# A change to a kernel

A Trainium2 kernel in raw Bass. Each change is traced through the code before it is run; then its result is given, and at the end why.

## The inputs

The reference program's inputs, by name, type and shape:

~~~text
L0_attn_x: float32 [1, 2048, 512]
L0_attn_Win: float32 [64, 512]
L0_attn_bin: float32 [64]
L0_attn_ln1_w: float32 [4, 64]
L0_attn_ln1_b: float32 [4, 64]
L0_attn_phz_re: float32 [4, 64]
L0_attn_phz_im: float32 [4, 64]
L0_attn_lc_re: float32 [4, 64]
L0_attn_lc_im: float32 [4, 64]
L0_attn_sc_lin: float32 [4, 64]
L0_attn_ln2_w: float32 [4, 64]
L0_attn_ln2_b: float32 [4, 64]
L0_attn_W1: float32 [4, 256, 64]
L0_attn_b1: float32 [4, 256]
L0_attn_W2: float32 [4, 64, 256]
L0_attn_b2: float32 [4, 64]
L0_attn_lnl_w: float32 [64]
L0_attn_lnl_b: float32 [64]
L0_attn_Wout: float32 [512, 64]
L0_attn_bout: float32 [512]
L0_ffn_codebook: float32 [8192, 8]
L0_ffn_idx_gate: int32 [1376, 64]
L0_ffn_idx_up: int32 [1376, 64]
L0_ffn_idx_down: int32 [512, 172]
~~~

## The kernel

This version passes the check below. Parts that the changes do not touch are left out, as marked.

~~~python
from contextlib import ExitStack
import numpy as np
import concourse.bass as bass
from concourse import mybir
F32 = mybir.dt.float32
F32R = mybir.dt.float32r
I32 = mybir.dt.int32
U16 = mybir.dt.uint16
ALU = mybir.AluOpType
ACT = mybir.ActivationFunctionType
P = 128
EPS = 1e-5
TINY = 1e-30
LN1_W, LN1_B, SC_LIN, LN2_W, LN2_B, B2, PHZ_RE, PHZ_IM, LC_RE, LC_IM, B1 = range(11)
PER_LAYER = 12
COS_C, SIN_C, DECAY, STATE0, B1P = 12, 13, 14, 15, 16
LAYER_COLS = 18
def build(nc, a, out):
    L, D = a["L0_attn_ln1_w"].shape
    T, V = a["L0_attn_x"].shape[1:]
    FF = a["L0_attn_W1"].shape[1]
    CB, CS = a["L0_ffn_codebook"].shape
    INNER = a["L0_ffn_idx_gate"].shape[0]
    C = 512
    NC = T // C
    NT = T // P
    TPC = C // P
    KT = V // P
    FK = FF // P
    FULL = INNER // P
    REST = INNER - FULL * P
    JG = V // CS
    JD = P // CS
    JH = JG // 2
    JP = JG + JH
    GROUPS = JP // JD
    QUADS = JP // 4
    TILES = FULL + 1
    PICKED = TILES - 1
    LOW = 512
    LT = LOW // P
    HIGH = CB // LOW
    SHARES = (6, 4)
    TURN_DOWN = (10, 5)
    FIRST_DOWN = 7
    AHEAD = 4
    NL = L * PER_LAYER
    LNL_W, LNL_B, BIN, ROWS = NL, NL + 1, NL + 2, NL + 3
    x_in = a["L0_attn_x"][0].rearrange("(t p) v -> p t v", p=P)
    y_out = out[0].rearrange("(t p) v -> p t v", p=P)
    ctx = ExitStack()
    attn_ctx = ExitStack()
    parts = nc.dram_tensor("index_parts", (PICKED, 2, JP, P), U16).ap()
    with ctx:
        def sb(name, shape, dt=F32, where=ctx):
            return where.enter_context(nc.sbuf_tensor(name, shape, dt))
        def sem(name):
            return ctx.enter_context(nc.semaphore(name))
        bank = [ctx.enter_context(nc.psum_tensor(f"bank{i}", [P, 512], F32)) for i in range(8)]
# ... lines 60 to 63 left out
        stage_down = [sb(f"stage_down{b}", [P, KT, P]) for b in range(2)]
        idx_gate = [sb(f"idx_gate{b}", [P, JH], I32) for b in range(2)]
        idx_down = [sb(f"idx_down{b}", [P, KT, JD], I32) for b in range(2)]
        stage_more = sb("stage_more", [P, JP * CS])
        idx_more = sb("idx_more", [P, JP], I32)
        stats = sb("stats", [P, NT, 6])
        mv = sb("mv", [P, NT, 2])
        rstd = sb("rstd", [P, NT])
        shift = sb("shift", [P, NT])
        eps = sb("eps", [P, 1])
        book = [sb(f"book{p}", [P, LT, CS * HIGH], F32R) for p in range(2)]
        adder = sb("adder", [P, 2 * P - CS], F32R)
        low_of = sb("low_of", [P, LT])
        high_of = sb("high_of", [P, 1])
        with attn_ctx:
            def at(name, shape, dt=F32):
                return sb(name, shape, dt, attn_ctx)
# ... lines 81 to 89 left out
            adder_in = at("adder_in", [P, 2 * P - CS])
            iota_low = at("iota_low", [P, LT], I32)
            iota_m = at("iota_m", [P, 1], I32)
            parts_t = at("parts_t", [JP, PICKED, 2, P], U16)
            rows = at("rows", [ROWS, P])
            cols = at("cols", [P, L, LAYER_COLS])
            last_cols = at("last_cols", [P, 3])
# ... lines 97 to 119 left out
            wint = at("wint", [P, KT, D])
            bout_row = at("bout_row", [1, V])
        xt, tabq, tmp = ff, g, xn
        high_f, low_f = (b[:, :, :].rearrange("p c n -> p (c n)")[:, 0:PICKED * JP] for b in (sq, rs))
        high_i, low_i = (b[:, :, :].bitcast(I32).rearrange("p c n -> p (c n)")[:, 0:PICKED * JP] for b in (sq, rs))
        picked_idx = high_i.rearrange("p (k j) -> p k j", k=PICKED)
        x1t_lo = sb("x1t_lo", [P, KT, T], F32R)
        wg = [sb(f"wg{b}", [P, 2, KT, P], F32R) for b in range(2)]
        wu = [sb(f"wu{b}", [P, 2, KT, P], F32R) for b in range(2)]
# ... lines 129 to 134 left out
        bc = [sb(f"bc{b}", [P, 2, 4 * P], U16) for b in range(4)]
# ... lines 136 to 143 left out
            stage_claimed spread_claimed rows_claimed lay_kept turn_begun turned_back stats_made""".split()
        s = {n: sem(n) for n in sem_names}
        ROW_DMAS = 10 + FK + 3
        block = ctx.enter_context(nc.Block())
        @block.sync
        def _(sp):
            ig, iu = a["L0_ffn_idx_gate"], a["L0_ffn_idx_up"]
            idn = a["L0_ffn_idx_down"].rearrange("(q p) j -> p q j", p=P)
            last = FULL * P
            def gate_index(b, k, waited):
                if waited is not None:
                    sp.wait_ge(s[f"gate_in{b}"], waited * (16 * JH))
                    sp.sem_inc(s["rows_claimed"], 1)
                sp.dma_start(idx_gate[b][:, :], ig[bass.ds(k * P, P), JH:JG]).then_inc(s[f"gate_index_in{b}"], 16)
            def down_index(b, k, waited):
                if waited is not None:
                    sp.wait_ge(s[f"down_in{b}"], waited * (16 * KT * JD))
                    sp.sem_inc(s["rows_claimed"], 1)
                sp.dma_start(idx_down[b][:, :, :], idn[:, :, bass.ds(k * JD, JD)]).then_inc(s[f"down_index_in{b}"], 16)
            def spread_parts(n, slots):
                for slot in slots:
                    sp.wait_ge(s["chosen_made"], n * QUADS + slot - 3 + AHEAD)
                    sp.sem_inc(s["spread_claimed"], 1)
                    src = parts[bass.ds(n, 1), :, 4 * slot:4 * slot + 4, :].rearrange("o m j p -> o m (j p)").to_broadcast([P, 2, 4 * P])
                    sp.dma_start(bc[slot % 4][:, :, :], src).then_inc(s[f"bc_in{slot % 4}"], 16)
            sp.dma_start(idx_more[:, 0:JG], iu[0:P, :]).then_inc(s["idx_more_in"], 16)
            sp.dma_start(idx_more[:, JG:JP], ig[0:P, 0:JH]).then_inc(s["idx_more_in"], 16)
            per_layer = ["L0_attn_ln1_w", "L0_attn_ln1_b", "L0_attn_sc_lin", "L0_attn_ln2_w", "L0_attn_ln2_b", "L0_attn_b2",
                         "L0_attn_phz_re", "L0_attn_phz_im", "L0_attn_lc_re", "L0_attn_lc_im"]
            for n, name in enumerate(per_layer):
                sp.dma_start(rows[n:NL:PER_LAYER, :].rearrange("l (o d) -> l o d", o=2),
                             a[name].rearrange("l (o d) -> l o d", o=1).to_broadcast([L, 2, D])).then_inc(s["rows_in"], 16)
            for k in range(FK):
                sp.dma_start(rows[B1 + k:NL:PER_LAYER, :], a["L0_attn_b1"][:, k * P:(k + 1) * P]).then_inc(s["rows_in"], 16)
            for n, name in ((LNL_W, "L0_attn_lnl_w"), (LNL_B, "L0_attn_lnl_b"), (BIN, "L0_attn_bin")):
                sp.dma_start(rows[n:n + 1, :].rearrange("r (o d) -> r o d", o=2),
                             a[name].rearrange("(r o d) -> r o d", r=1, o=1).to_broadcast([1, 2, D])).then_inc(s["rows_in"], 16)
            sp.dma_start(picked_idx[:, 0:PICKED - 1, 0:JG], iu[P:last, :].rearrange("(k p) j -> p k j", p=P)).then_inc(s["idx_in"], 16)
            sp.dma_start(picked_idx[:, 0:PICKED - 1, JG:JP], ig[P:last, 0:JH].rearrange("(k p) j -> p k j", p=P)).then_inc(s["idx_in"], 16)
            for b in range(2):
                gate_index(b, b, None)
                down_index(b, b, None)
            sp.wait_ge(s["idx_cleared"], 1)
            sp.dma_start(picked_idx[0:REST, PICKED - 1, 0:JG], iu[last:INNER, :]).then_inc(s["idx_in"], 16)
            sp.dma_start(picked_idx[0:REST, PICKED - 1, JG:JP], ig[last:INNER, 0:JH]).then_inc(s["idx_in"], 16)
            for half in range(2):
                sp.dma_start(book_in[:, 8 * half:8 * half + 8, :, :],
                             a["L0_ffn_codebook"][half * CB // 2:(half + 1) * CB // 2, :].rearrange("(h k p) e -> p h k e", k=LT, p=P)
                             ).then_inc(s["book_in"], 16)
            for k in range(PICKED):
                sp.wait_ge(s["parts_kept"], k + 1)
                sp.dma_start(parts[k].rearrange("m j p -> j m p"), parts_t[:, k, :, :]).then_inc(s["parts_out"], 16)
            sp.wait_ge(s["parts_out"], 16 * PICKED)
            sp.wait_ge(s["x1_lo"], NT)
            with sp.Fori(0, FULL // 2 - 1) as i:
                for b in range(2):
                    turned = TURN_DOWN[b] + 5
                    spread_parts(2 * i + b, range(4))
# ... lines 202 to 205 left out
            spread_parts(PICKED - 2, range(4))
            sp.wait_ge(s["gate_in0"], (FULL // 2) * (16 * JH))
            sp.dma_start(idx_gate[0][0:REST, :], ig[last:INNER, JH:JG]).then_inc(s["gate_index_in0"], 16)
            spread_parts(PICKED - 2, range(4, TURN_DOWN[0] + 5))
            sp.wait_ge(s["down_in0"], (FULL // 2) * (16 * KT * JD))
            sp.dma_start(idx_down[0][:, :, 0:REST // CS], idn[:, :, FULL * JD:]).then_inc(s["down_index_in0"], 16)
            spread_parts(PICKED - 2, range(TURN_DOWN[0] + 5, QUADS))
            spread_parts(PICKED - 1, range(QUADS))
# ... lines 214 to 218 left out
        def _(pool):
            pool.memset(ident[:, :], 0.0).then_inc(s["consts_made"], 1)
            pool.memset(perm[:, :], 0.0).then_inc(s["consts_made"], 1)
            pool.memset(dup_ident[:, :], 0.0).then_inc(s["consts_made"], 1)
            pool.wait_ge(s["consts_made"], 3)
            pool.affine_select(out=ident[:, :], in_=ident[:, :], compare_op=ALU.not_equal, fill=1.0, base=0,
                               pattern=[[-1, P]], channel_multiplier=1).then_inc(s["masks_made"], 1)
            for base, m in ((-D, perm), (D, perm), (0, dup_ident), (-D, dup_ident)):
                if base == D or (base == -D and m is dup_ident):
                    pool.wait_ge(s["masks_made"], 2 if m is perm else 4)
                pool.affine_select(out=m[:, :], in_=m[:, :], compare_op=ALU.not_equal, fill=1.0, base=base,
                                   pattern=[[-1, m.shape[1]]], channel_multiplier=1).then_inc(s["masks_made"], 1)
            pool.memset(adder_in[:, :], 0.0).then_inc(s["consts_made"], 1)
            pool.wait_ge(s["consts_made"], 4)
            block8 = adder_in[:, P - CS:P]
            pool.memset(block8, 1.0).then_inc(s["consts_made"], 1)
            pool.iota(iota_low[:, :], pattern=[[P, LT]], base=0, channel_multiplier=1).then_inc(s["iotas_made"], 1)
            pool.iota(iota_m[:, :], pattern=[[0, 1]], base=0, channel_multiplier=1).then_inc(s["iotas_made"], 1)
            pool.wait_ge(s["consts_made"], 5)
            pool.affine_select(out=block8, in_=block8, compare_op=ALU.is_ge, fill=0.0, base=0,
                               pattern=[[-HIGH, CS]], channel_multiplier=1).then_inc(s["masks_made"], 1)
            pool.wait_ge(s["masks_made"], 6)
            pool.affine_select(out=block8, in_=block8, compare_op=ALU.is_ge, fill=0.0, base=HIGH - 1,
                               pattern=[[HIGH, CS]], channel_multiplier=-1).then_inc(s["masks_made"], 1)
            def gather(dst, idx, sm):
                pool.indirect_dma_start(dst, None, a["L0_ffn_codebook"],
                                        bass.IndirectOffsetOnAxis(ap=idx, axis=0)).then_inc(sm, 16)
            def gather_gate(b, n):
                for j in range(JH):
                    gather(stage_gate[b][0:n, j * CS:(j + 1) * CS], idx_gate[b][0:n, j:j + 1], s[f"gate_in{b}"])
            def gather_down(b, jd):
                for q in range(KT):
                    for j in range(jd):
                        gather(stage_down[b][:, q, j * CS:(j + 1) * CS], idx_down[b][:, q, j:j + 1], s[f"down_in{b}"])
            def may_gather(index_in, arrived, turned):
                pool.wait_ge(s[index_in], arrived)
                pool.wait_ge(s["turned_stage"], turned)
                pool.sem_inc(s["stage_claimed"], 1)
            pool.wait_ge(s["idx_more_in"], 32)
            for j in range(JP):
                gather(stage_more[:, j * CS:(j + 1) * CS], idx_more[:, j:j + 1], s["more_in"])
            with pool.Fori(0, FULL // 2) as i:
                for b in range(2):
                    k = 2 * i + b
                    k = 2 * i + b
                    may_gather(f"gate_index_in{b}", i * 16 + 16, 2 * k - 3 + AHEAD)
                    gather_gate(b, P)
                    may_gather(f"down_index_in{b}", i * 16 + 16, 2 * k - 2 + AHEAD)
                    gather_down(b, JD)
            may_gather("gate_index_in0", (FULL // 2) * 16 + 16, 2 * FULL - 3 + AHEAD)
            gather_gate(0, REST)
            may_gather("down_index_in0", (FULL // 2) * 16 + 16, 2 * FULL - 2 + AHEAD)
            gather_down(0, REST // CS)
        @block.scalar
        def _(act):
            for c in range(NC):
                act.dma_start(x[:, c * TPC:(c + 1) * TPC, :], x_in[:, c * TPC:(c + 1) * TPC, :]).then_inc(s[f"x_in{c}"], 16)
            act.dma_start(win_in[:, :], a["L0_attn_Win"]).then_inc(s["w_in"], 16)
            act.dma_start(w1_in[:, :, :], a["L0_attn_W1"].rearrange("l (k p) d -> p (l k) d", p=P)).then_inc(s["w_in"], 16)
            act.dma_start(w2_in[:, :, :], a["L0_attn_W2"].rearrange("l d f -> d l f")).then_inc(s["w_in"], 16)
            act.dma_start(wout_in[:, :, :], a["L0_attn_Wout"].rearrange("(k p) d -> p k d", p=P)).then_inc(s["w_in"], 16)
            act.dma_start(bout_row[:, :], a["L0_attn_bout"].rearrange("(o v) -> o v", o=1)).then_inc(s["bout_in"], 16)
            def keep_x(t):
                act.wait_ge(s["turned_x"], t + 1)
                c = t // TPC
                if c >= 2:
                    act.wait_ge(s["h_sum"], c - 1)
                act.activation(xt[:, c % 2 * 2:c % 2 * 2 + 2, :, (t % TPC) * P:(t % TPC + 1) * P],
                               bank[4 + t % 4][:, :].rearrange("p (a b n) -> p a b n", a=2, b=2), ACT.Copy).then_inc(s["x_kept"], 1)
            def keep_h(c):
                act.wait_ge(s["h_sum"], c + 1)
                act.activation(h[:, c * C:(c + 1) * C], bank[c][0:D, :], ACT.Identity, bias=last_cols[0:D, 2:3]).then_inc(s["h_made"], 1)
# ... lines 291 to 296 left out
            act.wait_ge(s["mag_made"], 1)
            act.activation(cols[:, :, DECAY], small[:, 9, :], ACT.Tanh).then_inc(s["phase_tanh"], 1)
            act.wait_ge(s["cols_made"], 1)
            keep_h(0)
            for c in range(2, NC):
                for t in range(c * TPC, (c + 1) * TPC):
                    keep_x(t)
                keep_h(c - 1)
            keep_h(NC - 1)
            for k in range(PICKED):
                act.wait_ge(s["parts_turned"], k + 1)
                act.activation(parts_t[:, k, :, :], bank[4 + k % 4][0:JP, 0:2 * P].rearrange("j (m p) -> j m p", m=2),
                               ACT.Copy).then_inc(s["parts_kept"], 1)
            def root(dst, src):
                return act.activation(dst, src, ACT.Abs_reciprocal_sqrt, bias=eps[0:dst.shape[0], :])
            act.wait_ge(s["eps_made"], 1)
            with act.Fori(0, L) as l:
                act.wait_ge(s["h_made"], l * NC + NC)
                act.wait_ge(s["w_kept"], 5)
                act.activation(w1t[:, :], w1t_all[:, bass.ds(l, 1), :].rearrange("d o f -> d (o f)"), ACT.Copy).then_inc(s["w_copied"], 1)
                act.activation(w2t[:, :, :].rearrange("p k d -> p (k d)"),
                               w2t_all[:, bass.ds(l, 1), :, :].rearrange("p o k d -> p (o k d)"), ACT.Copy).then_inc(s["w_copied"], 1)
                for c in range(NC):
                    act.wait_ge(s["centred"], l * 2 * NC + c + 1)
                    act.activation(sq[:, c, :], bank[c][:, :], ACT.Square).then_inc(s["squared"], 1)
                for c in range(NC):
                    act.wait_ge(s["averaged"], l * 2 * NC + c + 1)
# ... lines 324 to 346 left out
            def keep_x1(t):
                act.wait_ge(s["x1_turned"], t + 1)
                act.activation(x1t_hi[:, :, t * P:(t + 1) * P], bank[4 + t % 4][:, :].rearrange("p (k n) -> p k n", k=KT),
                               ACT.Copy).then_inc(s["x1_hi"], 1)
            def normalize(t, shifted, signal):
                act.wait_ge(s["shift_made"], shifted)
                act.activation(x[:, t, :], x[:, t, :], ACT.Identity, bias=shift[:, t:t + 1], scale=rstd[:, t:t + 1]).then_inc(s[signal], 1)
# ... lines 354 to 359 left out
                if t >= 2:
                    keep_x1(t - 2)
            def keep_picked(b, n, g):
                act.wait_ge(s["summed"], n * QUADS + 4 * g + 4 + AHEAD)
                w, q = (wu[b], g) if g < KT else (wg[b], g - KT)
                act.activation(w[:, :, q, :], bank[3][:, 0:2 * P].rearrange("p (m n) -> p m n", m=2), ACT.Copy).then_inc(s["picked_kept"], 1)
            def gate_hi(b, k, n):
                act.wait_ge(s["turned_stage"], 2 * k + 1 + AHEAD)
                act.activation(wg[b][:, 0, 2:KT, 0:n], bank[0][:, 0:2 * P].rearrange("p (k n) -> p k n", k=2)[:, :, 0:n],
                               ACT.Copy).then_inc(s["w_hi"], 1)
            def down_hi(b, k, n):
                act.wait_ge(s["turned_stage"], 2 * k + 2 + AHEAD)
                act.activation(wd[b][0:n, 0, :], bank[2][0:n, :], ACT.Copy).then_inc(s["w_hi"], 1)
            def silu(b, k, n, c):
                act.wait_ge(s["gate_made"], NC * k + c + 1)
                act.wait_ge(s["act_lo_made"], NC * k + c - 1 + AHEAD)
                act.activation(prod[0:n, c % 2, :], bank[0][0:n, :], ACT.Silu).then_inc(s["gate_silu"], 1)
            def product_hi(b, k, n, c):
                act.wait_ge(s["product"], NC * k + c + 1 + AHEAD)
                act.activation(act_hi[0:n, b, c * C:(c + 1) * C], prod[0:n, c % 2, :], ACT.Copy).then_inc(s["act_hi_made"], 1)
            act.sem_inc(s["picked_kept"], AHEAD)
            act.sem_inc(s["gate_silu"], AHEAD)
            act.wait_ge(s["more_turned"], 1)
            act.activation(wu[0][:, 0, :, :], bank[1][:, :].rearrange("p (k n) -> p k n", k=KT), ACT.Copy).then_inc(s["more_hi"], 1)
            act.wait_ge(s["more_turned"], 2)
            act.activation(wg[0][:, 0, 0:2, :], bank[3][:, 0:2 * P].rearrange("p (k n) -> p k n", k=2), ACT.Copy).then_inc(s["more_hi"], 1)
            with act.Fori(0, FULL // 2) as i:
                for b in range(2):
                    k = 2 * i + b
# ... lines 389 to 402 left out
            def out_roots(c):
                act.wait_ge(s["aggregated"], NT + (c + 1) * TPC)
                tiles = slice(c * TPC, (c + 1) * TPC)
                root(rstd[:, tiles], mv[:, tiles, 1:2].rearrange("p t o -> p (t o)")).then_inc(s["rstd_made"], 1)
# ... lines 407 to 420 left out
        def _(pe):
            def mm(dst, lhs, rhs, start=True, stop=True):
                return pe.matmul(dst, lhs, rhs, start=start, stop=stop)
# ... lines 424 to 427 left out
            def turn_x(t):
                if t % TPC == 0:
                    pe.wait_ge(s[f"x_in{t // TPC}"], 16)
                if t >= 4:
                    pe.wait_ge(s["x_kept"], t - 3)
                for k in range(KT):
                    last = pe.transpose(bank[4 + t % 4][:, k * P:(k + 1) * P], x[:, t, k * P:(k + 1) * P], ident[:, :])
                last.then_inc(s["turned_x"], 1)
            def h_in(c):
                pe.wait_ge(s["x_kept"], (c + 1) * TPC)
                if c == 0:
                    pe.wait_ge(s["w_kept"], 5)
                    pe.wait_ge(s["b1_made"], 1)
                for k in range(KT):
                    last = mm(bank[c][0:D, :], wint[:, k, :], xt[:, c % 2 * 2 + k // 2, k % 2, :], k == 0, k == KT - 1)
                last.then_inc(s["h_sum"], 1)
# ... lines 444 to 474 left out
            pe.wait_ge(s["bout_made"], 1)
            h_in(NC - 1)
            pe.wait_ge(s["idx_split"], 1)
            for k in range(PICKED):
                if k < 4:
                    pe.wait_ge(s["x_kept"], NT)
                else:
                    pe.wait_ge(s["parts_kept"], k - 3)
                for m, part in enumerate((low_f, high_f)):
                    last = pe.transpose(bank[4 + k % 4][0:JP, m * P:(m + 1) * P], part[:, k * JP:(k + 1) * JP], ident[:, :])
                last.then_inc(s["parts_turned"], 1)
            pe.wait_ge(s["parts_kept"], PICKED)
            pe.wait_ge(s["means_made"], 3)
            pe.wait_ge(s["h_made"], NC)
            with pe.Fori(0, L) as l:
# ... lines 490 to 492 left out
                for c in range(NC):
                    pe.wait_ge(s["squared"], l * 2 * NC + c + 1)
                    mm(bank[4 + c][:, :], mean_p[:, :], sq[:, c, :]).then_inc(s["averaged"], 1)
                pe.wait_ge(s["layer_cols"], l + 1)
                for c in range(NC):
# ... lines 498 to 525 left out
            def turn_x1(t):
                pe.wait_ge(s["x1_made"], t + 1)
                if t >= 4:
                    pe.wait_ge(s["x1_lo"], t - 3)
                for k in range(KT):
                    last = pe.transpose(bank[4 + t % 4][:, k * P:(k + 1) * P], x[:, t, k * P:(k + 1) * P], ident[:, :])
                last.then_inc(s["x1_turned"], 1)
            pe.wait_ge(s["last_normed"], NC)
            for t in range(NT + 3):
# ... lines 535 to 538 left out
                if t >= 3:
                    turn_x1(t - 3)
            def exact3(dst, w, v, start, stop):
                mm(dst, w[0], v[0], start, False)
                mm(dst, w[0], v[1], False, False)
                return mm(dst, w[1], v[0], False, stop)
            def candidates(n, slot):
                pe.wait_ge(s["one_hot_made"], n * QUADS + slot + 1)
                pe.wait_ge(s["chosen_made"], n * QUADS + slot - 1 + AHEAD)
                for m in range(2):
                    for q in range(LT):
                        last = mm(bank[4 + 2 * (slot % 2) + m][:, :], book[m][:, q, :], one_hot[slot % 2][:, q, :], q == 0, q == LT - 1)
                last.then_inc(s["candidates"], 1)
            def add_up(n, slot):
                pe.wait_ge(s["chosen_made"], n * QUADS + slot + 1 + AHEAD)
                if slot % 4 == 0:
                    pe.wait_ge(s["picked_kept"], n * GROUPS + slot // 4 + AHEAD)
                for jj in range(4):
                    j = slot % 4 * 4 + jj
                    last = mm(bank[3][:, 0:2 * P].rearrange("p (m n) -> p m n", m=2), adder[:, P - CS - CS * j:2 * P - CS - CS * j],
                              chosen[slot % 2][:, :, jj * P:(jj + 1) * P], j == 0, j == JD - 1)
                last.then_inc(s["summed"], 1)
            def turn_gate(b, i, k, n):
                pe.wait_ge(s["gate_silu"], NC * k + AHEAD)
                pe.wait_ge(s[f"gate_in{b}"], i * (16 * JH) + 16 * JH)
                for q in range(2):
                    last = pe.transpose(bank[0][:, q * P:q * P + n], stage_gate[b][0:n, q * P:(q + 1) * P], ident[0:n, 0:n])
                last.then_inc(s["turned_stage"], 1)
            def turn_down(b, i, n):
                if b == 0:
                    pe.wait_ge(s["down_added"], NT * i + AHEAD)
                pe.wait_ge(s[f"down_in{b}"], i * (16 * KT * JD) + 16 * KT * (n // CS))
                for q in range(KT):
                    last = pe.transpose(bank[2][0:n, q * P:(q + 1) * P], stage_down[b][:, q, 0:n], ident[:, :])
                last.then_inc(s["turned_stage"], 1)
# ... lines 574 to 602 left out
                last.then_inc(s["down_made"], 1)
            pe.wait_ge(s["x1_hi"], NT)
            pe.wait_ge(s["x1_lo"], NT)
            pe.sem_inc(s["candidates"], AHEAD)
            pe.sem_inc(s["summed"], AHEAD)
            pe.wait_ge(s["more_in"], 16 * JP)
            for dst, first, count in ((1, 0, KT), (3, KT, 2)):
                for q in range(count):
                    last = pe.transpose(bank[dst][:, q * P:(q + 1) * P], stage_more[:, (first + q) * P:(first + q + 1) * P], ident[:, :])
                last.then_inc(s["more_turned"], 1)
            pe.wait_ge(s["more_hi"], 2)
            pe.wait_ge(s["more_lo"], 2)
            with pe.Fori(0, FULL // 2) as i:
                for b in range(2):
# ... lines 617 to 641 left out
        def _(v):
            chained = [0]
            def link(ins):
                chained[0] += 1
                ins.then_inc(s["link"], 1)
                v.wait_ge(s["link"], chained[0])
            def tt(o, x0, x1, op):
                return v.tensor_tensor(o, x0, x1, op)
            v.sem_inc(s["act_lo_made"], AHEAD)
            v.sem_inc(s["product"], AHEAD)
            v.sem_inc(s["down_added"], AHEAD)
            v.memset(picked_idx[REST:P, PICKED - 1, :], 0).then_inc(s["idx_cleared"], 1)
            v.memset(eps[:, :], EPS).then_inc(s["eps_made"], 1)
            v.memset(mean_p[:, :], 1.0 / P).then_inc(s["means_made"], 1)
            v.memset(mean_d[:, :], 1.0 / D).then_inc(s["means_made"], 1)
            v.memset(hn[D:D + 1, :], 1.0)
# ... lines 658 to 662 left out
            link(v.memset(tabq[D:P, :, 0:1], 1.0))
            v.wait_ge(s["masks_made"], 5)
            v.tensor_scalar(centre[:, 0:D], ident[0:D, 0:D], -1.0 / D, None, ALU.add)
            v.tensor_scalar(centre[:, D:P], ident[0:D, 0:D], -1.0 / D, None, ALU.add).then_inc(s["means_made"], 1)
            v.wait_ge(s["turned_w"], 1)
            v.tensor_copy(cols[:, :, 0:PER_LAYER], bank[0][:, 0:NL].rearrange("p (l k) -> p l k", l=L))
# ... lines 669 to 671 left out
            S = [small[:, n, :] for n in range(12)]
# ... lines 673 to 684 left out
            v.tensor_tensor(S[0], S[5], S[5], ALU.mult)
            link(tt(S[1], S[6], S[6], ALU.mult))
            tt(S[7], S[0], S[1], ALU.add).then_inc(s["q_made"], 1)
            v.wait_ge(s["idx_in"], 64)
            link(v.tensor_scalar(low_i, high_i, LOW - 1, None, ALU.bitwise_and))
            v.tensor_copy(low_f, low_i)
            link(v.tensor_scalar(high_i, high_i, LOW.bit_length() - 1, None, ALU.logical_shift_right))
            v.tensor_copy(high_f, high_i).then_inc(s["idx_split"], 1)
            v.wait_ge(s["turned_w"], 2)
            v.tensor_copy(w1t_all[:, 0:2, :].rearrange("d l f -> d (l f)"), bank[1][0:D, :]).then_inc(s["w_kept"], 1)
# ... lines 695 to 705 left out
            def unit(k, x0, y0):
                tt(S[0], x0, x0, ALU.mult)
                link(tt(S[1], y0, y0, ALU.mult))
                link(tt(S[4], S[0], S[1], ALU.add))
                link(v.tensor_scalar(S[0], S[4], -0.5, 1.5, ALU.mult, ALU.add))
                tt(cosp[:, :, k], x0, S[0], ALU.mult)
                link(tt(sinp[:, :, k], y0, S[0], ALU.mult))
# ... lines 713 to 742 left out
            tt(S[0], cols[:, :, LC_RE], tab[:, :, 1], ALU.mult)
            link(tt(S[1], cols[:, :, LC_IM], tabq[:, :, 1], ALU.mult))
            link(tt(S[4], S[0], S[1], ALU.subtract))
            tt(cols[:, :, STATE0], S[4], sg, ALU.mult)
            v.wait_ge(s["iotas_made"], 2)
            v.wait_ge(s["masks_made"], 7)
            v.wait_ge(s["book_in"], 32)
            v.tensor_copy(low_of[:, :], iota_low[:, :])
            link(v.tensor_scalar(iota_m[:, :], iota_m[:, :], HIGH - 1, None, ALU.bitwise_and))
            v.tensor_copy(high_of[:, :], iota_m[:, :])
            v.tensor_copy(adder[:, :], adder_in[:, :])
            for q in range(LT):
                link(v.tensor_copy(book[0][:, q, :].rearrange("p (e h) -> p h e", e=CS), book_in[:, :, q, :]))
                tt(book[1][:, q, :].rearrange("p (e h) -> p h e", e=CS), book_in[:, :, q, :],
                   book[0][:, q, :].rearrange("p (e h) -> p h e", e=CS).bitcast(F32), ALU.subtract).then_inc(s["book_made"], 1)
            v.wait_ge(s["b1_made"], 1)
            v.wait_ge(s["phase_tanh"], 1)
            with v.Fori(0, L) as l:
                v.wait_ge(s["h_made"], l * NC + NC)
                v.tensor_copy(tab_l[:, :], tab[:, bass.ds(l, 1), :].rearrange("p o c -> p (o c)"))
                v.tensor_copy(lay[:, :], cols[:, bass.ds(l, 1), :].rearrange("p o c -> p (o c)")).then_inc(s["lay_kept"], 1)
                v.wait_ge(s["lay_kept"], l + 1)
                v.tensor_scalar(turn_a[:, :], perm[:, :], lay[:, SIN_C:SIN_C + 1], None, ALU.mult).then_inc(s["turn_begun"], 1)
                v.tensor_scalar(scale_add[:, :], dup_ident[:, :], lay[:, SC_LIN:SC_LIN + 1], None, ALU.mult)
                v.wait_ge(s["turn_begun"], l + 1)
# ... lines 768 to 792 left out
                    v.wait_ge(s["ff_back"], l * NC + c + 1)
                    hc = h[:, c * C:(c + 1) * C]
                    v.scalar_tensor_tensor(hc, bank[c][0:D, :], lay[0:D, B2:B2 + 1], hc, ALU.add, ALU.add).then_inc(s["h_made"], 1)
            for c in range(NC):
                v.wait_ge(s["rooted"], L * 2 * NC + c + 1)
                v.scalar_tensor_tensor(hn[0:D, c * C:(c + 1) * C], bank[c][0:D, :], last_cols[0:D, 0:1], rs[0:D, c, :],
                                       ALU.mult, ALU.mult).then_inc(s["last_normed"], 1)
            def measure(t, n):
                v.bn_stats(stats[:, t, :], x[:, t, :]).then_inc(s["stats_made"], 1)
                v.wait_ge(s["stats_made"], n + 1)
                v.bn_aggr(mv[:, t, :], stats[:, t, :]).then_inc(s["aggregated"], 1)
            def make_shift(first, n, roots):
                v.wait_ge(s["rstd_made"], roots)
                tiles = slice(first, first + n)
                v.scalar_tensor_tensor(shift[:, tiles], mv[:, tiles, 0:1].rearrange("p t o -> p (t o)"), -1.0, rstd[:, tiles],
                                       ALU.mult, ALU.mult).then_inc(s["shift_made"], 1)
            def keep_lo(t):
                v.wait_ge(s["x1_hi"], t + 1)
                tt(x1t_lo[:, :, t * P:(t + 1) * P], bank[4 + t % 4][:, :].rearrange("p (k n) -> p k n", k=KT),
                   x1t_hi[:, :, t * P:(t + 1) * P].bitcast(F32), ALU.subtract).then_inc(s["x1_lo"], 1)
            for t in range(NT + 4):
                if t < NT:
# ... lines 815 to 820 left out
                if t >= 4:
                    keep_lo(t - 4)
            def one_hots(n, slot):
                v.wait_ge(s[f"bc_in{slot % 4}"], n * (16 * QUADS // 4) + 16 * (slot // 4) + 16)
                v.wait_ge(s["candidates"], n * QUADS + slot - 1 + AHEAD)
                for q in range(LT):
                    last = v.tensor_scalar(one_hot[slot % 2][:, q, :], bc[slot % 4][:, 0, :], low_of[:, q:q + 1], None,
                                           ALU.is_equal)
                last.then_inc(s["one_hot_made"], 1)
            def choose(n, slot):
                v.wait_ge(s["candidates"], n * QUADS + slot + 1 + AHEAD)
                v.wait_ge(s["summed"], n * QUADS + slot - 1 + AHEAD)
                for m in range(2):
                    last = v.scalar_tensor_tensor(chosen[slot % 2][:, m, :], bc[slot % 4][:, 1, :], high_of[:, 0:1],
                                                  bank[4 + 2 * (slot % 2) + m][:, :], ALU.is_equal, ALU.mult)
                last.then_inc(s["chosen_made"], 1)
            def gate_lo(b, k, n):
                v.wait_ge(s["w_hi"], 2 * k + 1)
                tt(wg[b][:, 1, 2:KT, 0:n], bank[0][:, 0:2 * P].rearrange("p (k n) -> p k n", k=2)[:, :, 0:n],
                   wg[b][:, 0, 2:KT, 0:n].bitcast(F32), ALU.subtract).then_inc(s["w_lo"], 1)
            def down_lo(b, k, n):
                v.wait_ge(s["w_hi"], 2 * k + 2)
                tt(wd[b][0:n, 1, :], bank[2][0:n, :], wd[b][0:n, 0, :].bitcast(F32), ALU.subtract).then_inc(s["w_lo"], 1)
            def product(b, k, n, c):
                v.wait_ge(s["up_made"], NC * k + c + 1)
                v.wait_ge(s["gate_silu"], NC * k + c + 1 + AHEAD)
                pc = prod[0:n, c % 2, :]
                tt(pc, pc, bank[1][0:n, :], ALU.mult).then_inc(s["product"], 1)
            def product_lo(b, k, n, c):
                v.wait_ge(s["act_hi_made"], NC * k + c + 1)
                tok = slice(c * C, (c + 1) * C)
                tt(act_lo[0:n, b, tok], prod[0:n, c % 2, :], act_hi[0:n, b, tok].bitcast(F32), ALU.subtract).then_inc(s["act_lo_made"], 1)
            def add_down(i, t, banks):
                v.wait_ge(s["down_made"], NT * i + t + 1)
                tt(x[:, t, :], x[:, t, :], bank[banks[t % len(banks)]][:, :], ALU.add).then_inc(s["down_added"], 1)
            v.sem_inc(s["chosen_made"], AHEAD)
            v.wait_ge(s["more_hi"], 1)
            tt(wu[0][:, 1, :, :], bank[1][:, :].rearrange("p (k n) -> p k n", k=KT), wu[0][:, 0, :, :].bitcast(F32), ALU.subtract
               ).then_inc(s["more_lo"], 1)
            v.wait_ge(s["more_hi"], 2)
            tt(wg[0][:, 1, 0:2, :], bank[3][:, 0:2 * P].rearrange("p (k n) -> p k n", k=2), wg[0][:, 0, 0:2, :].bitcast(F32), ALU.subtract
               ).then_inc(s["more_lo"], 1)
            with v.Fori(0, FULL // 2) as i:
                for b in range(2):
                    k = 2 * i + b
# ... lines 866 to 900 left out
_INS = ["L0_attn_x", "L0_attn_Win", "L0_attn_bin", "L0_attn_ln1_w", "L0_attn_ln1_b", "L0_attn_phz_re", "L0_attn_phz_im",
# ... lines 902 to 904 left out
def kernel(**inputs):
# ... lines 906 to 909 left out
    for name in _INS:
        array = np.ascontiguousarray(inputs[name])
        arrays[f"in_{name}"] = array
        args[name] = nc.dram_tensor(f"in_{name}", array.shape, mybir.dt.from_np(array.dtype), kind="ExternalInput").ap()
    shape = inputs["L0_attn_x"].shape
    out = nc.dram_tensor("out_x", shape, F32, kind="ExternalOutput").ap()
# ... lines 916 to 919 left out
~~~

## The check

Each version is built for the chip and then run in the instruction-level simulator with its race detector on. The run must end, and the outputs must be finite and agree with the reference within bounds. A version can fail by a data race, a semaphore race, a deadlock, NaN or inf, wrong values, a read of memory that it has not written, or a refusal by the build. The simulator fills memory that was never written with NaN and refuses most reads of bytes that still belong to an earlier tile. The race detector takes semaphore waits and drains, with what follows from them, as order. Queue order serves between TensorE's matmuls and transposes, except in the row-tile case below; on another engine it does not order a compute instruction's write after an earlier compute instruction's read, whatever the distance. It also counts as data races, when nothing orders them, two engines on one PSUM bank and 32-partition quadrant, reads included; two matmuls from different row tiles of one tiling mode into one bank and quadrant; and two Pool instructions in which different Q7 cores both read or both write the same 16 partitions, the cores being counted from each operand's start partition. A wait on an engine's compute instruction covers its earlier compute instructions. Most reads of SBUF or PSUM bytes last written under another tensor's name are refused, padding included.

## Change 1, to the kernel above

~~~diff
--- before.py
+++ after.py
@@ -43,6 +43,8 @@
     SHARES = (6, 4)
     TURN_DOWN = (10, 5)
     FIRST_DOWN = 7
+    EXTRA = 16
+    JE = JP - EXTRA
     AHEAD = 4
     NL = L * PER_LAYER
     LNL_W, LNL_B, BIN, ROWS = NL, NL + 1, NL + 2, NL + 3
@@ -50,7 +52,7 @@
     y_out = out[0].rearrange("(t p) v -> p t v", p=P)
     ctx = ExitStack()
     attn_ctx = ExitStack()
-    parts = nc.dram_tensor("index_parts", (PICKED, 2, JP, P), U16).ap()
+    parts = nc.dram_tensor("index_parts", (PICKED + 1, 2, JP, P), U16).ap()
     with ctx:
         def sb(name, shape, dt=F32, where=ctx):
             return where.enter_context(nc.sbuf_tensor(name, shape, dt))
@@ -64,8 +66,8 @@
         stage_down = [sb(f"stage_down{b}", [P, KT, P]) for b in range(2)]
         idx_gate = [sb(f"idx_gate{b}", [P, JH], I32) for b in range(2)]
         idx_down = [sb(f"idx_down{b}", [P, KT, JD], I32) for b in range(2)]
-        stage_more = sb("stage_more", [P, JP * CS])
-        idx_more = sb("idx_more", [P, JP], I32)
+        stage_more = sb("stage_more", [P, JE * CS])
+        idx_more = sb("idx_more", [P, JE], I32)
         stats = sb("stats", [P, NT, 6])
         mv = sb("mv", [P, NT, 2])
         rstd = sb("rstd", [P, NT])
@@ -90,7 +92,7 @@
             adder_in = at("adder_in", [P, 2 * P - CS])
             iota_low = at("iota_low", [P, LT], I32)
             iota_m = at("iota_m", [P, 1], I32)
-            parts_t = at("parts_t", [JP, PICKED, 2, P], U16)
+            parts_t = at("parts_t", [JP, PICKED + 1, 2, P], U16)
             rows = at("rows", [ROWS, P])
             cols = at("cols", [P, L, LAYER_COLS])
             last_cols = at("last_cols", [P, 3])
@@ -120,9 +122,9 @@
             wint = at("wint", [P, KT, D])
             bout_row = at("bout_row", [1, V])
         xt, tabq, tmp = ff, g, xn
-        high_f, low_f = (b[:, :, :].rearrange("p c n -> p (c n)")[:, 0:PICKED * JP] for b in (sq, rs))
-        high_i, low_i = (b[:, :, :].bitcast(I32).rearrange("p c n -> p (c n)")[:, 0:PICKED * JP] for b in (sq, rs))
-        picked_idx = high_i.rearrange("p (k j) -> p k j", k=PICKED)
+        high_f, low_f = (b[:, :, :].rearrange("p c n -> p (c n)")[:, 0:(PICKED + 1) * JP] for b in (sq, rs))
+        high_i, low_i = (b[:, :, :].bitcast(I32).rearrange("p c n -> p (c n)")[:, 0:(PICKED + 1) * JP] for b in (sq, rs))
+        picked_idx = high_i.rearrange("p (k j) -> p k j", k=PICKED + 1)
         x1t_lo = sb("x1t_lo", [P, KT, T], F32R)
         wg = [sb(f"wg{b}", [P, 2, KT, P], F32R) for b in range(2)]
         wu = [sb(f"wu{b}", [P, 2, KT, P], F32R) for b in range(2)]
@@ -144,6 +146,8 @@
             stage_claimed spread_claimed rows_claimed lay_kept turn_begun turned_back stats_made""".split()
         s = {n: sem(n) for n in sem_names}
         ROW_DMAS = 10 + FK + 3
+        def quads_before(n, slot):
+            return slot if n is None else n * QUADS + slot + EXTRA // 4
         block = ctx.enter_context(nc.Block())
         @block.sync
         def _(sp):
@@ -162,12 +166,12 @@
                 sp.dma_start(idx_down[b][:, :, :], idn[:, :, bass.ds(k * JD, JD)]).then_inc(s[f"down_index_in{b}"], 16)
             def spread_parts(n, slots):
                 for slot in slots:
-                    sp.wait_ge(s["chosen_made"], n * QUADS + slot - 3 + AHEAD)
+                    sp.wait_ge(s["chosen_made"], quads_before(n, slot) - 3)
                     sp.sem_inc(s["spread_claimed"], 1)
                     src = parts[bass.ds(n, 1), :, 4 * slot:4 * slot + 4, :].rearrange("o m j p -> o m (j p)").to_broadcast([P, 2, 4 * P])
                     sp.dma_start(bc[slot % 4][:, :, :], src).then_inc(s[f"bc_in{slot % 4}"], 16)
             sp.dma_start(idx_more[:, 0:JG], iu[0:P, :]).then_inc(s["idx_more_in"], 16)
-            sp.dma_start(idx_more[:, JG:JP], ig[0:P, 0:JH]).then_inc(s["idx_more_in"], 16)
+            sp.dma_start(idx_more[:, JG:JE], ig[0:P, 0:JH - EXTRA]).then_inc(s["idx_more_in"], 16)
             per_layer = ["L0_attn_ln1_w", "L0_attn_ln1_b", "L0_attn_sc_lin", "L0_attn_ln2_w", "L0_attn_ln2_b", "L0_attn_b2",
                          "L0_attn_phz_re", "L0_attn_phz_im", "L0_attn_lc_re", "L0_attn_lc_im"]
             for n, name in enumerate(per_layer):
@@ -183,18 +187,22 @@
             for b in range(2):
                 gate_index(b, b, None)
                 down_index(b, b, None)
-            sp.wait_ge(s["idx_cleared"], 1)
+            sp.wait_ge(s["idx_cleared"], 2)
+            sp.dma_start(picked_idx[:, PICKED, 0:EXTRA], ig[0:P, JH - EXTRA:JH]).then_inc(s["idx_in"], 16)
             sp.dma_start(picked_idx[0:REST, PICKED - 1, 0:JG], iu[last:INNER, :]).then_inc(s["idx_in"], 16)
             sp.dma_start(picked_idx[0:REST, PICKED - 1, JG:JP], ig[last:INNER, 0:JH]).then_inc(s["idx_in"], 16)
             for half in range(2):
                 sp.dma_start(book_in[:, 8 * half:8 * half + 8, :, :],
                              a["L0_ffn_codebook"][half * CB // 2:(half + 1) * CB // 2, :].rearrange("(h k p) e -> p h k e", k=LT, p=P)
                              ).then_inc(s["book_in"], 16)
-            for k in range(PICKED):
+            for k in range(PICKED + 1):
                 sp.wait_ge(s["parts_kept"], k + 1)
                 sp.dma_start(parts[k].rearrange("m j p -> j m p"), parts_t[:, k, :, :]).then_inc(s["parts_out"], 16)
-            sp.wait_ge(s["parts_out"], 16 * PICKED)
+            sp.wait_ge(s["parts_out"], 16 * (PICKED + 1))
             sp.wait_ge(s["x1_lo"], NT)
+            for slot in range(EXTRA // 4):
+                src = parts[PICKED:PICKED + 1, :, 4 * slot:4 * slot + 4, :].rearrange("o m j p -> o m (j p)").to_broadcast([P, 2, 4 * P])
+                sp.dma_start(bc[slot % 4][:, :, :], src).then_inc(s[f"bc_in{slot % 4}"], 16)
             with sp.Fori(0, FULL // 2 - 1) as i:
                 for b in range(2):
                     turned = TURN_DOWN[b] + 5
@@ -255,7 +263,7 @@
                 pool.wait_ge(s["turned_stage"], turned)
                 pool.sem_inc(s["stage_claimed"], 1)
             pool.wait_ge(s["idx_more_in"], 32)
-            for j in range(JP):
+            for j in range(JE):
                 gather(stage_more[:, j * CS:(j + 1) * CS], idx_more[:, j:j + 1], s["more_in"])
             with pool.Fori(0, FULL // 2) as i:
                 for b in range(2):
@@ -272,6 +280,8 @@
         @block.scalar
         def _(act):
             for c in range(NC):
+                if c == 1:
+                    act.wait_ge(s["rows_in"], 16 * ROW_DMAS)
                 act.dma_start(x[:, c * TPC:(c + 1) * TPC, :], x_in[:, c * TPC:(c + 1) * TPC, :]).then_inc(s[f"x_in{c}"], 16)
             act.dma_start(win_in[:, :], a["L0_attn_Win"]).then_inc(s["w_in"], 16)
             act.dma_start(w1_in[:, :, :], a["L0_attn_W1"].rearrange("l (k p) d -> p (l k) d", p=P)).then_inc(s["w_in"], 16)
@@ -303,7 +313,7 @@
                     keep_x(t)
                 keep_h(c - 1)
             keep_h(NC - 1)
-            for k in range(PICKED):
+            for k in range(PICKED + 1):
                 act.wait_ge(s["parts_turned"], k + 1)
                 act.activation(parts_t[:, k, :, :], bank[4 + k % 4][0:JP, 0:2 * P].rearrange("j (m p) -> j m p", m=2),
                                ACT.Copy).then_inc(s["parts_kept"], 1)
@@ -360,7 +370,7 @@
                 if t >= 2:
                     keep_x1(t - 2)
             def keep_picked(b, n, g):
-                act.wait_ge(s["summed"], n * QUADS + 4 * g + 4 + AHEAD)
+                act.wait_ge(s["summed"], quads_before(n, 4 * g + 4))
                 w, q = (wu[b], g) if g < KT else (wg[b], g - KT)
                 act.activation(w[:, :, q, :], bank[3][:, 0:2 * P].rearrange("p (m n) -> p m n", m=2), ACT.Copy).then_inc(s["picked_kept"], 1)
             def gate_hi(b, k, n):
@@ -377,12 +387,14 @@
             def product_hi(b, k, n, c):
                 act.wait_ge(s["product"], NC * k + c + 1 + AHEAD)
                 act.activation(act_hi[0:n, b, c * C:(c + 1) * C], prod[0:n, c % 2, :], ACT.Copy).then_inc(s["act_hi_made"], 1)
-            act.sem_inc(s["picked_kept"], AHEAD)
+            act.sem_inc(s["picked_kept"], AHEAD - 1)
             act.sem_inc(s["gate_silu"], AHEAD)
             act.wait_ge(s["more_turned"], 1)
             act.activation(wu[0][:, 0, :, :], bank[1][:, :].rearrange("p (k n) -> p k n", k=KT), ACT.Copy).then_inc(s["more_hi"], 1)
             act.wait_ge(s["more_turned"], 2)
-            act.activation(wg[0][:, 0, 0:2, :], bank[3][:, 0:2 * P].rearrange("p (k n) -> p k n", k=2), ACT.Copy).then_inc(s["more_hi"], 1)
+            act.activation(wg[0][:, 0, 0, :], bank[2][:, 0:P], ACT.Copy).then_inc(s["more_hi"], 1)
+            act.wait_ge(s["summed"], EXTRA // 4)
+            act.activation(wg[0][:, :, 1, :], bank[3][:, 0:2 * P].rearrange("p (m n) -> p m n", m=2), ACT.Copy).then_inc(s["picked_kept"], 1)
             with act.Fori(0, FULL // 2) as i:
                 for b in range(2):
                     k = 2 * i + b
@@ -475,7 +487,7 @@
             pe.wait_ge(s["bout_made"], 1)
             h_in(NC - 1)
             pe.wait_ge(s["idx_split"], 1)
-            for k in range(PICKED):
+            for k in range(PICKED + 1):
                 if k < 4:
                     pe.wait_ge(s["x_kept"], NT)
                 else:
@@ -483,7 +495,7 @@
                 for m, part in enumerate((low_f, high_f)):
                     last = pe.transpose(bank[4 + k % 4][0:JP, m * P:(m + 1) * P], part[:, k * JP:(k + 1) * JP], ident[:, :])
                 last.then_inc(s["parts_turned"], 1)
-            pe.wait_ge(s["parts_kept"], PICKED)
+            pe.wait_ge(s["parts_kept"], PICKED + 1)
             pe.wait_ge(s["means_made"], 3)
             pe.wait_ge(s["h_made"], NC)
             with pe.Fori(0, L) as l:
@@ -543,15 +555,17 @@
                 mm(dst, w[0], v[1], False, False)
                 return mm(dst, w[1], v[0], False, stop)
             def candidates(n, slot):
-                pe.wait_ge(s["one_hot_made"], n * QUADS + slot + 1)
-                pe.wait_ge(s["chosen_made"], n * QUADS + slot - 1 + AHEAD)
+                done = quads_before(n, slot)
+                pe.wait_ge(s["one_hot_made"], done + 1)
+                if n is not None or slot >= 2:
+                    pe.wait_ge(s["chosen_made"], done - 1)
                 for m in range(2):
                     for q in range(LT):
                         last = mm(bank[4 + 2 * (slot % 2) + m][:, :], book[m][:, q, :], one_hot[slot % 2][:, q, :], q == 0, q == LT - 1)
                 last.then_inc(s["candidates"], 1)
             def add_up(n, slot):
-                pe.wait_ge(s["chosen_made"], n * QUADS + slot + 1 + AHEAD)
-                if slot % 4 == 0:
+                pe.wait_ge(s["chosen_made"], quads_before(n, slot) + 1)
+                if n is not None and slot % 4 == 0:
                     pe.wait_ge(s["picked_kept"], n * GROUPS + slot // 4 + AHEAD)
                 for jj in range(4):
                     j = slot % 4 * 4 + jj
@@ -603,13 +617,16 @@
                 last.then_inc(s["down_made"], 1)
             pe.wait_ge(s["x1_hi"], NT)
             pe.wait_ge(s["x1_lo"], NT)
-            pe.sem_inc(s["candidates"], AHEAD)
-            pe.sem_inc(s["summed"], AHEAD)
-            pe.wait_ge(s["more_in"], 16 * JP)
-            for dst, first, count in ((1, 0, KT), (3, KT, 2)):
+            pe.wait_ge(s["more_in"], 16 * JE)
+            for dst, first, count in ((1, 0, KT), (2, KT, 1)):
                 for q in range(count):
                     last = pe.transpose(bank[dst][:, q * P:(q + 1) * P], stage_more[:, (first + q) * P:(first + q + 1) * P], ident[:, :])
                 last.then_inc(s["more_turned"], 1)
+            for slot in range(EXTRA // 4 + 1):
+                if slot < EXTRA // 4:
+                    candidates(None, slot)
+                if slot:
+                    add_up(None, slot - 1)
             pe.wait_ge(s["more_hi"], 2)
             pe.wait_ge(s["more_lo"], 2)
             with pe.Fori(0, FULL // 2) as i:
@@ -651,6 +668,7 @@
             v.sem_inc(s["product"], AHEAD)
             v.sem_inc(s["down_added"], AHEAD)
             v.memset(picked_idx[REST:P, PICKED - 1, :], 0).then_inc(s["idx_cleared"], 1)
+            v.memset(picked_idx[:, PICKED, EXTRA:JP], 0).then_inc(s["idx_cleared"], 1)
             v.memset(eps[:, :], EPS).then_inc(s["eps_made"], 1)
             v.memset(mean_p[:, :], 1.0 / P).then_inc(s["means_made"], 1)
             v.memset(mean_d[:, :], 1.0 / D).then_inc(s["means_made"], 1)
@@ -685,7 +703,7 @@
             v.tensor_tensor(S[0], S[5], S[5], ALU.mult)
             link(tt(S[1], S[6], S[6], ALU.mult))
             tt(S[7], S[0], S[1], ALU.add).then_inc(s["q_made"], 1)
-            v.wait_ge(s["idx_in"], 64)
+            v.wait_ge(s["idx_in"], 80)
             link(v.tensor_scalar(low_i, high_i, LOW - 1, None, ALU.bitwise_and))
             v.tensor_copy(low_f, low_i)
             link(v.tensor_scalar(high_i, high_i, LOW.bit_length() - 1, None, ALU.logical_shift_right))
@@ -744,17 +762,6 @@
             link(tt(S[1], cols[:, :, LC_IM], tabq[:, :, 1], ALU.mult))
             link(tt(S[4], S[0], S[1], ALU.subtract))
             tt(cols[:, :, STATE0], S[4], sg, ALU.mult)
-            v.wait_ge(s["iotas_made"], 2)
-            v.wait_ge(s["masks_made"], 7)
-            v.wait_ge(s["book_in"], 32)
-            v.tensor_copy(low_of[:, :], iota_low[:, :])
-            link(v.tensor_scalar(iota_m[:, :], iota_m[:, :], HIGH - 1, None, ALU.bitwise_and))
-            v.tensor_copy(high_of[:, :], iota_m[:, :])
-            v.tensor_copy(adder[:, :], adder_in[:, :])
-            for q in range(LT):
-                link(v.tensor_copy(book[0][:, q, :].rearrange("p (e h) -> p h e", e=CS), book_in[:, :, q, :]))
-                tt(book[1][:, q, :].rearrange("p (e h) -> p h e", e=CS), book_in[:, :, q, :],
-                   book[0][:, q, :].rearrange("p (e h) -> p h e", e=CS).bitcast(F32), ALU.subtract).then_inc(s["book_made"], 1)
             v.wait_ge(s["b1_made"], 1)
             v.wait_ge(s["phase_tanh"], 1)
             with v.Fori(0, L) as l:
@@ -793,6 +800,17 @@
                     v.wait_ge(s["ff_back"], l * NC + c + 1)
                     hc = h[:, c * C:(c + 1) * C]
                     v.scalar_tensor_tensor(hc, bank[c][0:D, :], lay[0:D, B2:B2 + 1], hc, ALU.add, ALU.add).then_inc(s["h_made"], 1)
+            v.wait_ge(s["iotas_made"], 2)
+            v.wait_ge(s["masks_made"], 7)
+            v.wait_ge(s["book_in"], 32)
+            v.tensor_copy(low_of[:, :], iota_low[:, :])
+            link(v.tensor_scalar(iota_m[:, :], iota_m[:, :], HIGH - 1, None, ALU.bitwise_and))
+            v.tensor_copy(high_of[:, :], iota_m[:, :])
+            v.tensor_copy(adder[:, :], adder_in[:, :])
+            for q in range(LT):
+                link(v.tensor_copy(book[0][:, q, :].rearrange("p (e h) -> p h e", e=CS), book_in[:, :, q, :]))
+                tt(book[1][:, q, :].rearrange("p (e h) -> p h e", e=CS), book_in[:, :, q, :],
+                   book[0][:, q, :].rearrange("p (e h) -> p h e", e=CS).bitcast(F32), ALU.subtract).then_inc(s["book_made"], 1)
             for c in range(NC):
                 v.wait_ge(s["rooted"], L * 2 * NC + c + 1)
                 v.scalar_tensor_tensor(hn[0:D, c * C:(c + 1) * C], bank[c][0:D, :], last_cols[0:D, 0:1], rs[0:D, c, :],
@@ -821,15 +839,17 @@
                 if t >= 4:
                     keep_lo(t - 4)
             def one_hots(n, slot):
-                v.wait_ge(s[f"bc_in{slot % 4}"], n * (16 * QUADS // 4) + 16 * (slot // 4) + 16)
-                v.wait_ge(s["candidates"], n * QUADS + slot - 1 + AHEAD)
+                v.wait_ge(s[f"bc_in{slot % 4}"], 16 if n is None else n * (16 * QUADS // 4) + 16 * (slot // 4) + 32)
+                if n is not None or slot >= 2:
+                    v.wait_ge(s["candidates"], quads_before(n, slot) - 1)
                 for q in range(LT):
                     last = v.tensor_scalar(one_hot[slot % 2][:, q, :], bc[slot % 4][:, 0, :], low_of[:, q:q + 1], None,
                                            ALU.is_equal)
                 last.then_inc(s["one_hot_made"], 1)
             def choose(n, slot):
-                v.wait_ge(s["candidates"], n * QUADS + slot + 1 + AHEAD)
-                v.wait_ge(s["summed"], n * QUADS + slot - 1 + AHEAD)
+                v.wait_ge(s["candidates"], quads_before(n, slot) + 1)
+                if n is not None or slot >= 2:
+                    v.wait_ge(s["summed"], quads_before(n, slot) - 1)
                 for m in range(2):
                     last = v.scalar_tensor_tensor(chosen[slot % 2][:, m, :], bc[slot % 4][:, 1, :], high_of[:, 0:1],
                                                   bank[4 + 2 * (slot % 2) + m][:, :], ALU.is_equal, ALU.mult)
@@ -853,13 +873,16 @@
             def add_down(i, t, banks):
                 v.wait_ge(s["down_made"], NT * i + t + 1)
                 tt(x[:, t, :], x[:, t, :], bank[banks[t % len(banks)]][:, :], ALU.add).then_inc(s["down_added"], 1)
-            v.sem_inc(s["chosen_made"], AHEAD)
             v.wait_ge(s["more_hi"], 1)
             tt(wu[0][:, 1, :, :], bank[1][:, :].rearrange("p (k n) -> p k n", k=KT), wu[0][:, 0, :, :].bitcast(F32), ALU.subtract
                ).then_inc(s["more_lo"], 1)
             v.wait_ge(s["more_hi"], 2)
-            tt(wg[0][:, 1, 0:2, :], bank[3][:, 0:2 * P].rearrange("p (k n) -> p k n", k=2), wg[0][:, 0, 0:2, :].bitcast(F32), ALU.subtract
-               ).then_inc(s["more_lo"], 1)
+            tt(wg[0][:, 1, 0, :], bank[2][:, 0:P], wg[0][:, 0, 0, :].bitcast(F32), ALU.subtract).then_inc(s["more_lo"], 1)
+            one_hots(None, 0)
+            for slot in range(EXTRA // 4):
+                if slot + 1 < EXTRA // 4:
+                    one_hots(None, slot + 1)
+                choose(None, slot)
             with v.Fori(0, FULL // 2) as i:
                 for b in range(2):
                     k = 2 * i + b
~~~

### Trace

1. Inventory, in diff order.
 - EXTRA=16 and JE=JP-16.
 - `parts` and `parts_t` get PICKED+1 entries; stage_more and idx_more shrink to JE; the sq/rs views widen to (PICKED+1)*JP columns.
 - `quads_before` is added, and the spread_parts wait uses it.
 - SP: a shorter idx_more DMA, idx_cleared 2, one more picked_idx DMA, one more parts DMA, four bc DMAs before the loop.
 - Pool gathers JE blocks. ACT waits on rows_in before x chunk 1 and does one more parts copy; picked_kept gets 3, and wg[0] is filled from banks 2 and 3.
 - PE: one more parts turn, no pre-increments of candidates and summed, bank 2 for the fifth block, four slots with n=None.
 - V: a second memset, idx_in 80, book block moved behind the layer loop, no chosen_made pre-increment, new one_hots/choose calls.

2. Shapes. `bank[...]` [P,512] viewed with k=KT gives KT=4 and V=512. The two book_in halves have 8 rows each, so HIGH=16. block8 is 16 blocks of CS within P, so CS=8. Then JG=64, JH=32, JP=96, QUADS=24, GROUPS=6, JD=16, JE=80. stage_more has 640 columns, five 128-blocks: four of up, one of gate. The new turns use first+q = 0..3 and 4, in range. Gate columns 16..31 of tile 0 go to picked tile PICKED, j=0..15, which is wg[0] block 1. The columns match.

3. Space. Per partition stage_more loses 512 bytes, idx_more 64, and parts_t gains 512. Neither phase grows.

4. Are the widened index views fully written? `picked_idx[:, PICKED, 0:EXTRA]` comes by DMA, `EXTRA:JP` by memset. idx_cleared reaches 2 and SP waits for 2. idx_in gets 2+3 DMAs, 80, and V waits for 80. Reading all PICKED+1 tiles is covered. Whether the views fit sq depends on INNER; sq is indexed by NC chunks of 512, 2048 columns if NC=4, room for 21 tiles.

5. Parts. PE turns k=0..PICKED through banks 4+k%4; from k=4 it waits `parts_kept` k-3, the copy that freed the bank. ACT copies and SP writes PICKED+1 parts, and SP waits for 16*(PICKED+1) before any bc read from DRAM. All increments are needed, so early engine completions cannot satisfy that wait. PE also waits parts_kept PICKED+1 before layers overwrite sq/rs.

6. `act.wait_ge(s["rows_in"], 16 * ROW_DMAS)`: can SP be stuck before these DMAs? It issues them with no wait in front, 10+FK+3 of them, exactly ROW_DMAS. No cycle, and the wait is for the full total.

7. Moved book block. Its waits on iotas_made, masks_made and book_in move along. Links inside keep build order, and no printed loop body uses link. low_of, high_of and adder are read much later: the later links cover low_of and high_of, and PE sees adder and book through one_hot_made or chosen_made, later V instructions. Could later tensors placed over book_in or iota_low be written while V still reads? x1t_lo follows x1_turned, which follows x1_made (incremented by ACT's `normalize`, which waits for V's shift_made); SP's bc waits for x1_lo. That chain passes through V after the block. book_made has no printed waiter; book_in's definition is left out.

8. Start of the extra slots. PE has waited x1_hi and x1_lo NT, so banks 4..7 are free. It turns into bank 1 then bank 2. ACT copies bank 1, then bank 2; V subtracts each after more_hi 1 and 2. ACT and V never hold one bank together: ACT's next bank is 3. more_hi and more_lo still reach 2, which PE waits for before bank 1 or 2 is rewritten in the loop.

9. Extra slots by hand.
 - V: one_hots 0, one_hots 1, choose 0 (candidates 1), one_hots 2 (candidates 1), choose 1 (candidates 2), one_hots 3 (candidates 2), choose 2 (candidates 3, summed 1), choose 3 (candidates 4, summed 2).
 - PE: cand 0, cand 1, add 0 (chosen 1), cand 2 (one_hot 3, chosen 1), add 1, cand 3 (chosen 2), add 2, add 3.
 
 V's one_hots 2 needs only candidates 1, already issued; each wait has its increment ahead of it. one_hot[0] is rewritten after cand 0, chosen[0] after add 0, banks 4 and 5 after choose 0. V's first one_hot write has no candidates wait, but more_hi 2 leads through ACT to PE past its x1 waits.

10. bc. Each of four slots gets 16 on its own semaphore. Loop n=0 slot 0 in SP waits chosen_made 4-3=1, which covers one_hots 0 and choose 0 on V; slot 3 waits 4. V then waits bc_in0 32 at n=0 slot 0, and 48 at slot 4. A middle trip, n=5 slot 7: 5*96+16+32=528, and bc_in3 has had 1+30+2=33 DMAs, 528. The last, n=PICKED-1 slot 23, adds 80+32=112, seven DMAs for the extra plus six. No increment can come early, since the next DMA on that slot needs a later choose.

11. Counts in the loop. quads_before(n,slot) adds 4, as AHEAD did, and four real increments replace the pre-increments for candidates, chosen_made and summed. one_hot_made had no AHEAD; its wait is now done+1, n=0 slot 0 giving 5 after four real ones. Left-out callers only pass n and slot.

12. add_up(None,0) has no picked_kept wait; bank 3's earlier readers precede PE's x1 waits (lines 535 to 538 left out). ACT reads bank 3 after summed 4. picked_kept is 3+1=4, and add_up(0,0) waits 0+0+4, thus after ACT's read. keep_picked(n=0,g=0) waits summed 8.

13. Does PE read wg[0] block 1 before ACT wrote it? PE's more_hi 2 does not cover that activation. The gate product also needs blocks 2 and 3, written by gate_hi(0,0), issued later on ACT, and w_hi or w_lo covers earlier ACT work. add_up(0,0)'s wait covers it too. The exact gate wait lies in left-out lines. Operands are legal: ACT reads PSUM and writes SBUF just as keep_picked does, and adder sums j=0..15 into partitions 8j with start at j=0 and stop at 15.

14. Weighing. No printed line yields a fault. The riskiest access is wg[0][:, :, 1, :], closed for bank 3 by `pe.wait_ge(s["picked_kept"], n * GROUPS + slot // 4 + AHEAD)` and for the reader by the later w_hi. What remains is a hidden wait on book_made or parts_out. The forecast is a pass.

Verdict before the run: it passes the check (chance of passing: 82 in 100).

### Result

The version failed with a data race.

~~~text
RaceCondition: Single-core race (core 0)
READ(cols) without proper synchronization with prior op WRITE(cols) which is DVE instruction #199, but this READ is only synchronized with DVE instructions through #198.
Prior Instruction I-4772 : DVE TensorTensor wait:S[link]>=99 out=[dt.float32@cols_set+15:[[72, 128], [18, 4]]] in=[dt.float32@small_set+16:[[48, 128], [1, 4]], dt.float32@sgn_set:[[1, 128], [0, 4]]] op=AluOpType.mult 
Current Instruction I-4792 : DVE TensorCopy out=[dt.float32@lay_set:[[18, 128], [1, 18]]] in=[dt.float32@cols_set:R[DVE_tmp_4797][[72, 128], [1, 18]]]  update:S[lay_kept]++1
~~~

## Why change 1 failed

Another version passed the same check. Against the failing version:

~~~diff
--- before.py
+++ after.py
@@ -761,7 +761,7 @@
             tt(S[0], cols[:, :, LC_RE], tab[:, :, 1], ALU.mult)
             link(tt(S[1], cols[:, :, LC_IM], tabq[:, :, 1], ALU.mult))
             link(tt(S[4], S[0], S[1], ALU.subtract))
-            tt(cols[:, :, STATE0], S[4], sg, ALU.mult)
+            link(tt(cols[:, :, STATE0], S[4], sg, ALU.mult))
             v.wait_ge(s["b1_made"], 1)
             v.wait_ge(s["phase_tanh"], 1)
             with v.Fori(0, L) as l:
~~~

V writes `tt(cols[:, :, STATE0], S[4], sg, ALU.mult)` with no increment, and the next engine instruction that touches `cols` is `v.tensor_copy(lay[:, :], cols[:, bass.ds(l, 1), :]...)` at the head of the layer loop. The message names this pair, I-4772 and I-4792: the write is DVE instruction #199, and the read is ordered only through #198. The `link` before it (`S[link]>=99`) covers the producer of S[4], not the write.

In the passing kernel the book block stood between the two. Its first `link(v.tensor_scalar(iota_m...))` increments after the write and V waits on it; a wait on an engine's compute instruction covers its earlier compute instructions, so the STATE0 write was covered, and the later links covered it again. Change 1 moved that block behind the layer loop. What remains, `b1_made`, `phase_tanh` and `h_made`, did not cover #199, as the message shows.

The repair wraps the write in `link(...)`, a real completion wait, hence a cure. The rule comes from the message and the Trainium skill's VectorE page, which says the DRAIN does not make a same-engine read-after-write safe and reports stale reads with consecutive instructions. The same page says that one intervening DVE op removes the staleness it measured, and the copy into `tab_l` stands between the write and the read here. Whether a chip would read stale data is therefore not shown; the race detector asks for a wait either way.

The trace in hindsight. Step 7 went wrong. It checked the waits that the moved block carried along and its own readers, and concluded "Links inside keep build order, and no printed loop body uses link." It never asked which earlier writes those links had been closing for the code left behind. The diff prints the unlinked `tt(cols[:, :, STATE0], S[4], sg, ALU.mult)` directly above the removed lines, and the kernel prints the copy of `cols` into `lay` at the head of the loop below them, with only `v.wait_ge(s["b1_made"], 1)`, `v.wait_ge(s["phase_tanh"], 1)`, the `h_made` wait and the unsignalled copy into `tab_l` between. STATE0 is column 15 of LAYER_COLS 18, so the copy reads it.

Step 14 then said "No printed line yields a fault", which is false, and named wg[0] as the riskiest access, though the moved block was riskier. A smaller slip: step 2 calls block8 16 blocks of CS, but its two selects keep CS columns with HIGH partitions each, so it is 8 groups of 16; CS=8 still stands.

To carry over. When a block with semaphore waits is moved away on VectorE, list the unsignalled writes just before its old place and find what completion wait still covers each before its first reader there.
